# A change to a kernel

A Trainium2 kernel in Tile. Each change is traced through the code before it is run; then its result is given, and at the end why.

## The inputs

The reference program's inputs, by name, type and shape:

~~~text
L0_attn_x: float32 [2, 2048, 256]
L0_attn_w_qkv: float32 [768, 256]
L0_attn_b_qkv: float32 [768]
L0_attn_w_o: float32 [256, 256]
L0_attn_b_o: float32 [256]
L0_ffn_W_Q: float32 [256, 256]
L0_ffn_W_K: float32 [256, 256]
L0_ffn_W_O: float32 [256, 256]
L0_ffn_W_inv: float32 [256, 256]
L0_ffn_V_fwd: float32 [8, 256, 64]
L0_ffn_W_fwd: float32 [8, 256, 64]
L0_ffn_U_fwd: float32 [8, 256, 64]
L0_ffn_b_fwd: float32 [8, 256]
L0_ffn_V_inv: float32 [8, 256, 64]
L0_ffn_W_inv_exp: float32 [8, 256, 64]
L0_ffn_U_inv: float32 [8, 256, 64]
L0_ffn_b_inv: float32 [8, 256]
L0_ffn_router_w1: float32 [256, 256]
L0_ffn_router_b1: float32 [256]
L0_ffn_router_w2: float32 [8, 256]
L0_ffn_router_b2: float32 [8]
L0_ffn_alpha_bi: float32 []
L0_ffn_expert_bias: float32 [8]
L1_attn_w_qkv: float32 [256, 768]
L1_attn_b_qkv: float32 [768]
L1_attn_w_out: float32 [256, 256]
L1_attn_b_out: float32 [256]
L1_ffn_weight: float32 [256, 256]
L1_ffn_gate_w: float32 [8, 256]
L1_ffn_lora_U: float32 [8, 16, 256]
L1_ffn_lora_V: float32 [8, 256, 16]
~~~

## The kernel

This version passes the check below. Parts that the changes do not touch are left out, as marked.

~~~python
from contextlib import ExitStack
import numpy as np
import concourse.bass as bass
import concourse.tile as tile
from concourse import mybir
from concourse._compat import with_exitstack
from concourse.masks import make_identity
F32 = mybir.dt.float32
I32 = mybir.dt.int32
AF = mybir.ActivationFunctionType
ALU = mybir.AluOpType
AX = mybir.AxisListType
PSUM = bass.MemoryType.PSUM
P = 128
D = 256
NC = D // P
H = 16
HD = D // H
NG = 4
HP = 32
HV = HD + 1
TB = 512
KE = 8
R0 = 64
R1 = 16
EPS = 1e-5
MASKED = -1e30
LOWEST = -3e38
@with_exitstack
def two_layers(ctx: ExitStack, tc: tile.TileContext, a, out):
    nc = tc.nc
    B, T = a["shape"]
    N = B * T
    NT = T // P
    NB = T // TB
    const = ctx.enter_context(tc.tile_pool(name="const", bufs=1))
    big = ctx.enter_context(tc.tile_pool(name="big", bufs=1))
    x = [big.tile([P, NC, T], F32, name=f"x{b}", tag=f"x{b}") for b in range(B)]
    xn = [big.tile([P, NC, T], F32, name=f"xn{b}", tag=f"xn{b}") for b in range(B)]
    gt = [big.tile([P, NC, T], F32, name=f"gt{b}", tag=f"gt{b}") for b in range(B)]
    def load_x(b, n):
        nc.sync.dma_start(
            out=x[b][:, :, bass.ts(n, TB)],
            in_=a["x"][:, bass.ds(b * T + n * TB, TB)].rearrange("(c p) n -> p c n", p=P),
        )
    ident = const.tile([P, P], F32, name="ident")
    make_identity(nc, ident)
    eps_t = const.tile([P, 1], F32, name="eps_t")
    nc.vector.memset(eps_t, EPS)
    def load(pool, name, shape, src, eng):
        t = pool.tile(shape, F32, name=name, tag=name)
        eng.dma_start(out=t, in_=src)
        return t
    def rows(ap):
        return ap.rearrange("(c p) m -> p c m", p=P)
    wat = ctx.enter_context(tc.tile_pool(name="wat", bufs=1))
    def weight(l, kind, issue=lambda i: i):
        t = wat.tile([P, NC, D], F32, name=f"w{kind}{l}", tag=f"w{kind}")
        issue(nc.sync.dma_start(out=t, in_=rows(a[f"w{kind}{l}"])))
        return t
    def biases(l):
        return {b: load(wat, f"{b}{l}", [P, NC], a[f"{b}{l}"], nc.sync) for b in ("bq", "bk", "bo", "bv")}
    def whole_bias(A, ps):
        for oc in range(NC):
            for c in range(NC):
                nc.tensor.matmul(
                    ps[:, oc : oc + 1], A["o"][:, c, bass.ts(oc, P)], A["bv"][:, c : c + 1],
                    start=(c == 0), stop=(c == NC - 1),
                )
        nc.vector.tensor_tensor(A["bo"], A["bo"], ps[:, :NC], ALU.add)
    QT = TB // P
    def factors(f, mv, issue=lambda i: i):
        issue(nc.scalar.activation(f[:, 0, :], mv[:, :, 1], AF.Sqrt, bias=eps_t))
        nc.vector.reciprocal(f[:, 0, :], f[:, 0, :])
        nc.vector.scalar_tensor_tensor(f[:, 1, :], mv[:, :, 0], -1.0, f[:, 0, :], ALU.mult, ALU.mult)
    def resting(b, n, half):
        return xn[b][:, half, bass.ts(n, TB)].rearrange("p (t d) -> p t d", d=D)
    def norm_there(b, n, half, bank, tmp, mv, copy, issue=lambda i: i):
        H2 = QT // 2
        xt = bank().rearrange("p (t d) -> p t d", d=D)
        for t in range(H2):
            for c in range(NC):
                i = nc.tensor.transpose(
                    xt[:, t, bass.ts(c, P)], x[b][:, c, bass.ds(n * TB + (half * H2 + t) * P, P)], ident
                )
                if t + c == 0:
# ... lines 87 to 89 left out
        st = tmp.tile([P, H2, 6], F32, name="st2", tag="st2", bufs=1)
# ... lines 91 to 94 left out
    def norm_apply(b, n, f):
        for t in range(QT):
            rest = resting(b, n, t // 2)[:, t % 2, :]
            if t % 2:
                nc.scalar.activation(rest, rest, AF.Identity, scale=f[:, 0, t : t + 1], bias=f[:, 1, t : t + 1])
            else:
                nc.vector.tensor_scalar(rest, rest, f[:, 0, t : t + 1], f[:, 1, t : t + 1], ALU.mult, ALU.add)
    def norm_back(b, n, bank):
        xb = [bank() for _ in range(NC)]
        for c in range(NC):
            for t in range(QT):
                nc.tensor.transpose(
                    xb[c][:, bass.ts(t, P)], resting(b, n, t // 2)[:, t % 2, bass.ts(c, P)], ident
                )
        for c in range(NC):
            (nc.scalar.copy, nc.vector.tensor_copy)[c](xn[b][:, c, bass.ts(n, TB)], xb[c])
    def layer_norms(blocks, tmp, ps, between=lambda r: None):
        def go(b, n):
            xt = ps.tile([P, QT, D], F32, name="xt", tag="xt")
            st = tmp.tile([P, QT, 6], F32, name="st", tag="st")
            mv = tmp.tile([P, QT, 2], F32, name="mv", tag="mv")
            for t in range(QT):
                for c in range(NC):
                    nc.tensor.transpose(xt[:, t, bass.ts(c, P)], x[b][:, c, bass.ds(n * TB + t * P, P)], ident)
            for t in range(QT):
                nc.vector.bn_stats(st[:, t, :], xt[:, t, :])
            for t in range(QT):
                nc.vector.bn_aggr(mv[:, t, :], st[:, t, :])
            f = tmp.tile([P, 2, QT], F32, name="f", tag="f")
            factors(f, mv)
            return b, n, xt, f
        def back(b, n, xt, f):
            xc = tmp.tile([P, QT, D], F32, name="xc", tag="xc")
            for t in range(QT):
                nc.scalar.activation(
                    xc[:, t, :], xt[:, t, :], AF.Identity, scale=f[:, 0, t : t + 1], bias=f[:, 1, t : t + 1]
                )
            xb = ps.tile([P, NC, TB], F32, name="xb", tag="xb", bufs=1)
            for c in range(NC):
                for t in range(QT):
                    nc.tensor.transpose(xb[:, c, bass.ts(t, P)], xc[:, t, bass.ts(c, P)], ident)
            for c in range(NC):
                (nc.scalar.copy, nc.vector.tensor_copy)[c](xn[b][:, c, bass.ts(n, TB)], xb[:, c, :])
        held = None
        for r in range(len(blocks) + 1):
            first = go(*blocks[r]) if r < len(blocks) else None
            if held:
                back(*held)
            held = first
            between(r)
    def softmax8(pool, lg, groups, name):
        mx = pool.tile([P, groups], F32, name=f"mx_{name}", tag=f"mx_{name}")
        nc.vector.tensor_reduce(mx, lg, AX.X, ALU.max)
        nc.vector.tensor_tensor(lg, lg, mx[:, :, None].to_broadcast([P, groups, KE]), ALU.subtract)
        nc.scalar.activation(lg, lg, AF.Exp)
        rec = pool.tile([P, groups], F32, name=f"rec_{name}", tag=f"rec_{name}")
        nc.vector.tensor_reduce(mx, lg, AX.X, ALU.add)
        nc.vector.reciprocal(rec, mx)
        return rec
    qd = ctx.enter_context(tc.tile_pool(name="qd", bufs=1, space=bass.MemoryType.DRAM)).tile(
        [2, B, H, HP, T], F32, name="qd"
    )
    with tc.tile_pool(name="fw", bufs=1) as fw:
        FV = fw.tile([P, NC, 2 * KE * R0], F32, name="FV")
        FW = fw.tile([P, NC, 2 * KE * R0], F32, name="FW")
        RW = fw.tile([P, NC, 2 * D], F32, name="RW")
        UO = fw.tile([P, 2 * KE * R0 // P, D], F32, name="UO")
        bO = fw.tile([HP + 2 * KE, D], F32, name="bO")
        twice = [slice(r * HP, r * HP + 2 * KE) for r in range(NC)]
        HK = KE * R0
        with tc.tile_pool(name="raw", bufs=1) as raw, tc.tile_pool(name="tn", bufs=2) as tn, tc.tile_pool(
            name="pn", bufs=2, space=PSUM
        ) as pn, tc.tile_pool(name="ps_f", bufs=2, space=PSUM) as ps_f:
# ... lines 168 to 185 left out
            bT = raw.tile([P, NC, HP + 2 * KE], F32, name="bT")
# ... lines 187 to 189 left out
            aq = raw.tile([P, NC, D], F32, name="aq")
            ak = raw.tile([P, NC, D], F32, name="ak")
            steps = []
            flip = [0]
            def product(dst, lT, m, rhs):
                def step(mc):
                    width = rhs.shape[-1]
                    mm = min(P, m - mc * P)
                    ps = ps_f.tile([P, TB], F32, name="psf", tag="psf")
                    for c in range(NC):
                        nc.tensor.matmul(
                            ps[:mm, :width], lT[:, c, mc * P : mc * P + mm], rhs[:, c, :],
                            start=(c == 0), stop=(c == NC - 1),
                        )
                    flip[0] ^= 1
                    (nc.scalar.copy if flip[0] else nc.vector.tensor_copy)(dst(mc), ps[:mm, :width])
                for mc in range((m + P - 1) // P):
                    steps.append(lambda mc=mc: step(mc))
            product(lambda m: aq[:, m, :], wiT, D, wq)
            product(lambda m: ak[:, m, :], wiT, D, wk)
# ... lines 210 to 217 left out
            def some(r):
                for _ in range(2):
                    if r and steps:
                        steps.pop(0)()
            layer_norms([(b, n) for b in range(B) for n in range(NB)], tn, pn, some)
            while steps:
                steps.pop(0)()
        gateT = wat.tile([P, NC, HP], F32, name="gateT")
# ... lines 226 to 228 left out
        w2 = fw.tile([P, NC, HP], F32, name="w2")
# ... lines 230 to 235 left out
        pos = fw.tile([P, B, NT], I32, name="pos")
        nc.gpsimd.iota(pos, pattern=[[0, B], [P, NT]], base=1, channel_multiplier=1)
        rn = fw.tile([P, B * NT], F32, name="rn")
        nc.vector.tensor_copy(rn, pos.rearrange("p b t -> p (b t)"))
# ... lines 240 to 243 left out
        ones = fw.tile([P, TB], F32, name="ones")
        nc.vector.memset(ones, 1.0)
        zeros = fw.tile([P, TB], F32, name="zeros")
        nc.vector.memset(zeros, 0.0)
        for b in range(B):
            for i, t in ((0, ones), (1, zeros)):
                for half in range(NC):
                    nc.sync.dma_start(
                        out=qd[i, b, bass.ts(half, H // NC), HD:, :], in_=t[:, None, :].to_broadcast([P, NB, TB])
                    )
        lg = fw.tile([P, B * NT, 2 * KE], F32, name="lg")
        NCH = 2 * HK // P
        with tc.tile_pool(name="pa", bufs=2, space=PSUM) as pa, tc.tile_pool(
            name="pa1", bufs=1, space=PSUM
        ) as pa1, tc.tile_pool(name="wd", bufs=1, space=bass.MemoryType.DRAM) as wdp:
            wd = [wdp.tile([2 * KE, T], F32, name=f"wd{b}", tag=f"wd{b}") for b in range(B)]
            def hidden(tr, b, n):
                cols = bass.ts(n, TB)
                hs = []
                for br in range(2):
                    h = tr.tile([P, NC, TB], F32, name="h", tag=f"h{br}")
                    for hc in range(NC):
                        ph = pa.tile([P, TB], F32, name="ph", tag="a", bufs=3)
# ... lines 267 to 271 left out
                        nc.scalar.activation(h[:, hc, :], ph, AF.Gelu, bias=b1[:, hc : hc + 1])
                    hs.append(h)
                return hs
            def logits(tr, b, n, hs):
                pl = pa1.tile([P, TB // 2], F32, name="pl", tag="s")
                for hc in range(NC):
                    for q in range(4):
                        nc.tensor.matmul(
                            pl[q * HP : (q + 1) * HP, :], w2[:, hc, :], hs[q % 2][:, hc, bass.ts(q // 2, TB // 2)],
                            start=(hc == 0), stop=(hc == NC - 1),
                        )
                sl = tr.tile([P, TB // 2], F32, name="sl", tag="sl")
                nc.vector.tensor_copy(sl, pl)
                return sl
            def tokens(b, n, sl):
                pt = pa.tile([P, 2, P], F32, name="plt", tag="y")
                for i in range(2):
                    nc.tensor.transpose(pt[:, i, :], sl[:, bass.ts(i, P)], ident)
                t0 = (b * NB + n) * (TB // P)
                for i in range(2):
                    nc.vector.tensor_tensor(
                        lg[:, t0 + i : t0 + TB // P : 2, :].rearrange("p h (r k) -> p h r k", k=KE),
                        pt[:, i, :].rearrange("p (h r w) -> p h r w", h=2, r=2)[:, :, :, :KE],
                        b2[:, None, None, :].to_broadcast([P, 2, 2, KE]), ALU.add,
                    )
            def weights(tr, b):
                G = NT * 2
                lgv = lg[:, b * NT : (b + 1) * NT, :].rearrange("p t (r k) -> p (t r) k", k=KE)
                rec = softmax8(tr, lgv, G, "r")
                recv = rec.rearrange("p (t r) -> p t r", r=2)
                rnb = rn[:, b * NT : (b + 1) * NT]
                nc.vector.tensor_tensor(recv, recv, rnb[:, :, None].to_broadcast([P, NT, 2]), ALU.mult)
                nc.vector.tensor_scalar(recv[:, :, 1], recv[:, :, 1], alpha, None, ALU.mult)
                nc.vector.tensor_tensor(lgv, lgv, rec[:, :, None].to_broadcast([P, G, KE]), ALU.mult)
            def turned(pool, b):
                for n in range(NB):
                    pw = pa1.tile([2 * KE, TB], F32, name="pw", tag="s")
                    for t in range(TB // P):
                        nc.tensor.transpose(pw[:, bass.ts(t, P)], lg[:, (b * NB + n) * (TB // P) + t, :], ident)
                    wo = pool.tile([2 * KE, TB], F32, name="wo", tag="wo", bufs=2)
                    nc.scalar.copy(wo, pw)
                    nc.sync.dma_start(out=wd[b][:, bass.ts(n, TB)], in_=wo)
            with tc.tile_pool(name="tr", bufs=2) as tr:
# ... lines 315 to 328 left out
                whole_bias(A0, pa1.tile([P, TB], F32, name="pbias", tag="s"))
            with tc.tile_pool(name="ta", bufs=2) as ta:
                for b in range(B):
                    prev = None
                    for n in range(NB):
                        cols = bass.ts(n, TB)
                        cum = ta.tile([P, NC, TB], F32, name="cum", tag="cum")
                        for c in range(NC):
                            first = 0.0 if prev is None else prev[:, c, TB - 1 : TB]
                            nc.vector.tensor_tensor_scan(
                                cum[:, c, :], ones, xn[b][:, c, cols], first, ALU.mult, ALU.add
                            )
                        prev = cum
                        wT = ta.tile([HP + 2 * KE, TB], F32, name="wT", tag="wT")
                        for r in twice:
                            nc.sync.dma_start(out=wT[r, :], in_=wd[b][:, cols])
                        po = [pa1.tile([P, TB], F32, name=f"po{oc}", tag=f"o{oc}") for oc in range(NC)]
                        def gather(ch, pr):
                            for oc in range(NC):
                                nc.tensor.matmul(
                                    po[oc], UO[:, ch, bass.ts(oc, P)], pr, start=(ch == 0), stop=False
                                )
                        held = None
                        for ch in range(NCH):
                            we = ta.tile([P, TB], F32, name="we", tag="we", bufs=8)
# ... lines 354 to 358 left out
                            px = pa.tile([P, TB], F32, name="px", tag="a", bufs=3)
                            py = pa.tile([P, TB], F32, name="py", tag="y")
                            for c in range(NC):
                                nc.tensor.matmul(
                                    px, FV[:, c, bass.ts(ch, P)], xn[b][:, c, cols], start=(c == 0), stop=(c == NC - 1)
                                )
                            for c in range(NC):
                                nc.tensor.matmul(
                                    py, FW[:, c, bass.ts(ch, P)], cum[:, c, :], start=(c == 0), stop=(c == NC - 1)
                                )
                            xs = ta.tile([P, TB], F32, name="xs", tag="xs")
                            nc.vector.tensor_tensor(xs, we, px, ALU.mult)
                            pr = ta.tile([P, TB], F32, name="pr", tag="pr", bufs=3)
                            nc.vector.tensor_tensor(pr, xs, py, ALU.mult)
                            if held is not None:
                                gather(*held)
                            held = (ch, pr)
                        gather(*held)
                        for oc, r in enumerate(twice):
                            nc.tensor.matmul(po[oc], bO[r, bass.ts(oc, P)], wT[r, :], start=False, stop=True)
                        if b == 0 and n == 0:
                            turned(ta, 1)
                        for oc in range(NC):
                            nc.scalar.activation(gt[b][:, oc, cols], po[oc], AF.Silu)
                            up = ta.tile([P, TB], F32, name="up", tag="up")
                            nc.vector.scalar_tensor_tensor(
                                up, xn[b][:, oc, cols], A0["bo"][:, oc : oc + 1], gt[b][:, oc, cols], ALU.add, ALU.mult
                            )
                            nc.gpsimd.tensor_tensor(x[b][:, oc, cols], x[b][:, oc, cols], up, ALU.add)
    kq_jobs = [(n, i, hf) for n in range(NB) for i in range(2) for hf in range(NC)]
    def keys_queries(A, b, n, i, hf, bank, place):
        w, bias = ((A["k"], A["bk"]), (A["q"], A["bq"]))[i]
        ps = bank()
        for c in range(NC):
            nc.tensor.matmul(
                ps, w[:, c, bass.ts(hf, P)], xn[b][:, c, bass.ts(n, TB)], start=(c == 0), stop=(c == NC - 1)
            )
        sb = place()
        nc.scalar.activation(sb, ps, AF.Identity, bias=bias[:, hf : hf + 1])
        nc.sync.dma_start(out=qd[i, b, bass.ts(hf, H // NC), :HD, bass.ts(n, TB)], in_=sb)
    def attention(A, scale, local, final, start=None, projected=False):
        items = [(b, g, n) for b in range(B) for g in range(NG) for n in range(NB)]
        PAD = 64 if local else 0
        NV = NT + 1 if local else NT
        TT = TB // P
        U = TT // 2 if local else NT
        LEAD = 3
        DEL = 2 if local else 1
        with ExitStack() as st:
            pool = lambda name, bufs, **kw: st.enter_context(tc.tile_pool(name=name, bufs=bufs, **kw))
            kq, vp, dr = pool("kq", 1), pool("vp", 1), pool("dr", 1, space=bass.MemoryType.DRAM)
            vs = [vp.tile([P, NV, (H - 1) * HV + HP], F32, name=f"v{b}", tag=f"v{b}") for b in range(B)]
            qs = [kq.tile([P, T], F32, name=f"q{i}", tag=f"q{i}") for i in range(2)]
            ks = [kq.tile([P, T + 2 * PAD], F32, name=f"k{i}", tag=f"k{i}") for i in range(2)]
            ad = [dr.tile([NG, HP, TB], F32, name=f"ad{i}", tag=f"ad{i}") for i in range(3)]
            rd = [dr.tile([NG, TB], F32, name=f"rd{i}", tag=f"rd{i}") for i in range(3)]
            for t in vs:
                nc.gpsimd.memset(t, 1.0)
            if local:
                for k in ks:
                    nc.gpsimd.memset(k[:, :PAD], 0.0)
                    nc.gpsimd.memset(k[:, PAD + T :], 0.0)
                for v in vs:
                    nc.gpsimd.memset(v[:PAD, 0, :], 0.0)
                    nc.gpsimd.memset(v[PAD:, NV - 1, :], 0.0)
            def values(b, c, bank, copy):
                lo = c * P - PAD
                t0, t1 = max(lo, 0), min(lo + P, T)
                p0, p1 = t0 - lo, t1 - lo
                ps = bank()[:, :D]
                for dc in range(NC):
                    nc.tensor.matmul(
                        ps[p0:p1, :], xn[b][:, dc, t0:t1], A["v"][:, dc, :], start=(dc == 0), stop=(dc == NC - 1)
                    )
                copy(
                    vs[b][p0:p1, c, : H * HV].rearrange("p (h w) -> p h w", w=HV)[:, :, :HD],
                    ps[p0:p1, :].rearrange("p (h w) -> p h w", w=HD),
                )
            with tc.tile_pool(name="pj", bufs=4) as pj, tc.tile_pool(name="pp", bufs=6, space=PSUM) as pp:
                bank = lambda: pp.tile([P, TB], F32, name="pp", tag="pp")
                for job in () if projected else kq_jobs:
                    keys_queries(A, 0, *job, bank, lambda: pj.tile([P, TB], F32, name="sb", tag="sb"))
                for c in range(NV):
                    values(0, c, bank, nc.vector.tensor_copy)
            mp, op = pool("mp", 2), pool("op", 1)
            hp = [slice(j * HP, (j + 1) * HP) for j in range(NG)]
            ep = None if local else pool("ep", 8)
            pmax, pm = pool("pmax", 2, space=PSUM), pool("pexp", 4, space=PSUM)
            if local:
                mask = mp.tile([P, 2 * P], F32, name="mask", bufs=1)
                nc.vector.memset(mask, 0.0)
                nc.gpsimd.affine_select(
                    out=mask, in_=mask, compare_op=ALU.is_ge, fill=MASKED, base=0,
                    pattern=[[1, 2 * P]], channel_multiplier=-1,
                )
                nc.gpsimd.affine_select(
                    out=mask, in_=mask, compare_op=ALU.is_ge, fill=MASKED, base=P,
                    pattern=[[-1, 2 * P]], channel_multiplier=1,
                )
                efirst = xn[1].rearrange("p c t -> p (c t)").rearrange("p (i s c f) -> p i s c f", i=4, c=2, f=P)
                elast = op.tile([P, 2, 4, 2, P], F32, name="elast")
                ecount = [0]
                def exponentials():
                    r = ecount[0] % 6
                    ecount[0] += 1
                    return efirst[:, r] if r < 4 else elast[:, r - 4]
            def tiles(i):
                b, g, n = items[i]
                return qs[(b * NG + g) % 2], ks[(b * NG + g) % 2], vs[b]
            def fetch(bg, lo=0, hi=T):
                if bg >= B * NG:
                    return
                b, g = divmod(bg, NG)
                k0, k1 = max(lo - PAD, 0), (T if hi == T else hi - PAD)
                for i, t in ((1, qs[bg % 2]), (0, ks[bg % 2])):
                    to, s = (slice(lo, hi), slice(lo, hi)) if i else (slice(PAD + k0, PAD + k1), slice(k0, k1))
                    nc.sync.dma_start(out=t[:, to], in_=qd[i, b, bass.ts(g, NG), :, s].rearrange("h w t -> (h w) t"))
            def vcols(g, j):
                h = g * NG + j
                return slice(h * HV, h * HV + HP)
            part = {}
            def scores(second, first, es):
                pieces, tasks = [], []
                apart = second and first
                if second:
                    i, u = second
                    b, g, n = items[i]
                    q, k, _ = tiles(i)
                    if local:
                        qt = n * TT + 2 * u
                        segs = [
                            (P, 3 * P, bass.ts(qt + 1, P), bass.ds(qt * P, 2 * P)),
                            (0, P, bass.ts(qt, P), bass.ts(qt, P)),
                            (3 * P, 4 * P, bass.ts(qt + 2, P), bass.ts(qt + 1, P)),
                        ]
                    else:
                        segs = [(0, TB, bass.ts(u, P), bass.ts(n, TB))]
                    if local:
                        slots = [exponentials() for _ in range(2)]
                        for j in range(NG):
                            es[j] = slots[j // 2][:, 2 * (j % 2) : 2 * (j % 2) + 2].rearrange("p s c f -> p (s c f)")
                    else:
                        for j in range(NG):
                            es[j] = ep.tile([P, TB], F32, name="e", tag="e")
                    spare = None
                    for j in range(NG):
                        if not apart and j >= 2:
                            if spare is None:
                                spare = pmax.tile([P, 2, TB], F32, name="sk2", tag="sq")
                            t = spare[:, j - 2]
                        else:
                            t = pm.tile([P, TB], F32, name="sk", tag="m")
                        when = 2 * (j // 2) if apart else 0
                        for lo, hi, ks_, qs_ in segs:
                            pieces.append((when, t[:, lo:hi], k[hp[j], ks_], q[hp[j], qs_]))
                            when += 2 * (hi - lo) / TB
                        tasks.append((es[j], t))
                pairs = []
                if first:
                    i1, u1 = first
                    b1, g1, n1 = items[i1]
                    q1, k1, _ = tiles(i1)
                    if i1 not in part:
                        part[i1] = (
                            mp.tile([P, NG, TT], F32, name="mx", tag="mx"),
                            None if local else mp.tile([P, NG, TT, NB], F32, name="part", tag="part"),
                        )
                    mx, pt = part[i1]
                    for pair in ((2, 3), (0, 1)):
                        sq = pmax.tile([P, 2, TB], F32, name="sq", tag="sq")
                        pairs.append((pair, sq))
                        for d, j in enumerate(pair):
                            when = (2, 2, 0, 0)[j] if apart else 0
                            if local:
                                for t in range(2):
                                    qt, lo, hi = reach(n1, u1, t)
                                    pieces.append((
                                        when + t, sq[:, d, t * 2 * P + lo : t * 2 * P + hi],
                                        q1[hp[j], bass.ts(qt, P)], k1[hp[j], qt * P + lo : qt * P + hi],
                                    ))
                            else:
                                t, kb = divmod(u1, NB)
                                pieces.append((
                                    when, sq[:, d], q1[hp[j], bass.ds(n1 * TB + t * P, P)], k1[hp[j], bass.ts(kb, TB)]
                                ))
                for _, o, lhs, rhs in sorted(pieces, key=lambda x_: x_[0]):
                    nc.tensor.matmul(o, lhs, rhs, start=True, stop=True)
                for pair, sq in pairs:
                    if local:
                        for d, j in enumerate(pair):
                            for t in range(2):
                                qt, lo, hi = reach(n1, u1, t)
                                seen = mp.tile([P, 2 * P], F32, name="seen", tag="seen")
                                nc.vector.tensor_tensor_reduce(
                                    seen[:, lo:hi], sq[:, d, t * 2 * P + lo : t * 2 * P + hi], mask[:, lo:hi],
                                    1.0, LOWEST, ALU.add, ALU.max, mx[:, j, 2 * u1 + t : 2 * u1 + t + 1],
                                )
                    else:
                        nc.vector.tensor_reduce(pt[:, pair[0] : pair[1] + 1, t, kb], sq, AX.X, ALU.max)
                if first and not local and u1 == U - 1:
                    nc.vector.tensor_reduce(mx, pt, AX.X, ALU.max)
                for r, (e, t) in enumerate(tasks):
                    nc.scalar.activation(e, t, AF.Exp, scale=scale)
                if second and local:
                    for e in slots[::-1]:
                        for c, sign in ((0, -1), (1, 1)):
                            nc.gpsimd.affine_select(
                                out=e[:, :, c, :], in_=e[:, :, c, :], compare_op=ALU.is_ge, fill=0.0, base=0,
                                pattern=[[0, 4], [sign, P]], channel_multiplier=-sign,
                            )
            def reach(n, u, t):
                qt = n * TT + 2 * u + t
                return qt, (PAD if qt == 0 else 0), (2 * P - PAD if qt == NT - 1 else 2 * P)
            pin = tc.keep_in_program_order
            def place_max(i):
                b, g, n = items[i]
                q = tiles(i)[0]
                mx, _ = part.pop(i)
                ps = pm.tile([NG * TT, P], F32, name="pmx", tag="m")
                nc.tensor.transpose(ps, mx.rearrange("p j t -> p (j t)"), ident)
                row = mp.tile([NG * TT, P], F32, name="row", tag="row", bufs=2 if local else 1)
                if local:
                    pin(nc.scalar.activation(row, ps, AF.Copy, scale=-1.0))
                else:
                    nc.vector.tensor_scalar(row, ps, -1.0, None, ALU.mult)
                pin((nc.scalar if local else nc.sync).dma_start(
                    out=q[HD:P:HP, bass.ts(n, TB)].rearrange("j (t c) -> j t c", c=P), in_=row
                ))
            held = []
            avs = {}
            def weigh(i, u, es):
                b, g, n = items[i]
                if u == 0:
                    avs[i] = op.tile([P, TB], F32, name="av", tag="av", bufs=3 if local else 2)
                acc = pm.tile([P, TB], F32, name="acc", tag="m")
                if local:
                    qt = n * TT + 2 * u
                    parts = ((0, 0, P, qt), (0, P, 3 * P, qt + 1), (P, 3 * P, 4 * P, qt + 2))
                else:
                    parts = ((0, 0, TB, u),)
                for r, (o, lo, hi, kt) in enumerate(parts):
                    for j in range(NG):
                        nc.tensor.matmul(
                            acc[hp[j], o : o + hi - lo], vs[b][:, kt, vcols(g, j)], es[j][:, lo:hi],
                            start=(r == 0), stop=(r == len(parts) - 1), skip_group_check=local,
                        )
                if local:
                    nc.scalar.copy(avs[i][:, bass.ts(u, 2 * P)], acc[:, : 2 * P])
                elif i * U + u >= len(items) * U - U - LEAD and u:
                    nc.vector.tensor_tensor(avs[i], avs[i], acc, ALU.add)
                elif u == 0:
                    nc.scalar.copy(avs[i], acc)
                else:
                    more = op.tile([P, TB], F32, name="more", tag="more", bufs=2)
                    nc.scalar.copy(more, acc)
                    nc.gpsimd.tensor_tensor(avs[i], avs[i], more, ALU.add)
            def together(b, g, n):
                lo = g % 2 * NG * HD
                return xn[0 if local else b][lo : lo + NG * HD, g // 2, bass.ts(n, TB)]
            divs = {}
            def away(i):
                pin(nc.sync.dma_start(out=ad[i % 3].rearrange("j w f -> (j w) f"), in_=avs.pop(i)))
            def flat(d):
                return d.rearrange("j (r e) -> r j e", r=P // NG)
            def compact(i):
                divs[i] = op.tile([P, NG * TB // P], F32, name="dn", tag="dn", bufs=3)
                pin(nc.sync.dma_start(out=divs[i], in_=flat(ad[i % 3][:, HD, :])))
                pin(nc.sync.dma_start(out=together(*items[i]), in_=ad[i % 3][:, :HD, :].rearrange("j d f -> d j f")))
            def invert(i):
                pin(nc.vector.reciprocal(divs[i], divs[i]))
            def write(i):
                pin(nc.sync.dma_start(out=flat(rd[i % 3]), in_=divs[i]))
            def spread(i):
                lo = items[i][1] % 2 * NG * HD
                recb = op.tile([P, TB], F32, name="recb", tag="recb", bufs=2)
                divs[i] = recb[lo : lo + NG * HD, :]
                pin(nc.sync.dma_start(out=divs[i], in_=rd[i % 3][None, :, :].to_broadcast([HD, NG, TB])))
            def divide(i):
                b, g, n = items[i]
                pin(
                    (nc.vector if local and i % 2 else nc.gpsimd).tensor_tensor(together(b, g, n), together(b, g, n), divs.pop(i), ALU.mult)
                )
            def last_there(i):
                av = avs.pop(i)
                ps = pm.tile([P, TT, NG, HP], F32, name="tr", tag="m")
                for t in range(TT):
                    nc.tensor.transpose(ps[:, t].rearrange("p j w -> p (j w)"), av[:, bass.ts(t, P)], ident)
                rec = op.tile([P, TT, NG], F32, name="dn", tag="dn", bufs=3)
                o = divs[i] = op.tile([P, TT, HD, NG], F32, name="over", tag="recb", bufs=2)
                nc.vector.reciprocal(rec, ps[:, :, :, HD])
                nc.vector.tensor_tensor(
                    o.rearrange("p t d j -> p t j d"), ps[:, :, :, :HD],
                    rec[:, :, :, None].to_broadcast([P, TT, NG, HD]), ALU.mult,
                )
            def last_back(i):
                b, g, n = items[i]
                lo = g % 2 * NG * HD
                o = divs.pop(i).rearrange("p t d j -> p t (d j)")
                ps = pm.tile([P, TB], F32, name="of", tag="m")[lo : lo + NG * HD, :]
                for t in range(TT):
                    nc.tensor.matmul(ps[:, bass.ts(t, P)], o[:, t], ident, start=True, stop=True)
                nc.scalar.copy(together(b, g, n), ps)
            def project(i, oc):
                b, g, n = items[i]
                cols = bass.ts(n, TB)
                pr = pm.tile([P, TB], F32, name="pr", tag="m")
# ... lines 665 to 669 left out
                up = op.tile([P, TB], F32, name="upd", tag="upd", bufs=2 if local else 1)
                nc.vector.tensor_tensor(up, gt[b][:, oc, cols], pr, ALU.mult)
                ends = final and i == len(items) - 1
                (nc.vector if ends else nc.gpsimd).tensor_tensor(x[b][:, oc, cols], x[b][:, oc, cols], up, ALU.add)
                if ends:
                    nc.sync.dma_start(out=out[bass.ts(oc, P), bass.ds(b * T + n * TB, TB)], in_=x[b][:, oc, cols])
                elif final and oc == NC - 1:
                    nc.sync.dma_start(
                        out=out[:, bass.ds(b * T + n * TB, TB)].rearrange("(c p) n -> p c n", p=P),
                        in_=x[b][:, :, cols],
                    )
            total = len(items) * U
            after = {}
            def at(s, f, *args):
                after.setdefault(s, []).append((f, args))
            for i, (b, g, n) in enumerate(items):
                at(i * U - LEAD, place_max, i)
                end = (i + 1) * U
# ... lines 688 to 695 left out
                if g == NG - 1:
                    for oc in range(NC):
                        at(end + DEL + hops[-1] + oc, project, i, oc)
                if local and n == NB // 2 - 1:
                    at(end, fetch, b * NG + g + 2, 0, T // 2)
                if n == NB - 1:
# ... lines 702 to 704 left out
            if not local:
                single = lambda: pm.tile([P, TB], F32, name="xb", tag="m")
                mv = op.tile([P, NT, 2], F32, name="mv", tag="mv")
                nf = op.tile([P, 2, NT], F32, name="nf", tag="nf")
                tile_of = lambda n: slice(n * QT, (n + 1) * QT)
                logit = {}
                def back(n):
                    norm_back(0, n, single)
                    logit[n] = ep.tile([P, TB], F32, name="sl", tag="e")[:, :P]
# ... lines 714 to 744 left out
            bank = lambda: pm.tile([P, TB], F32, name="pp", tag="m")
            turn = [0]
            def place():
                turn[0] += 1
                if local:
                    return elast.rearrange("p i s c f -> p (i s c f)")[:, bass.ts(turn[0] % 4, TB)]
                return ep.tile([P, TB], F32, name="sb", tag="e")
            jobs = []
# ... lines 753 to 758 left out
            for s in range(-(U + LEAD), max(after) + 1):
                s1 = s + U + LEAD
                es = {}
                scores(divmod(s, U) if 0 <= s < total else None, divmod(s1, U) if s1 < total else None, es)
                if s < 0:
                    left = count * -(s + 1) // (U + LEAD)
                    while len(jobs) > left:
                        jobs.pop(0)()
                if 0 <= s < total:
                    held.append((s, es))
                if held and held[0][0] <= s - DEL:
                    s0, es = held.pop(0)
                    weigh(*divmod(s0, U), es)
                for f, args in after.get(s, []):
                    f(*args)
    lg1 = wat.tile([P, B * NT, KE], F32, name="lg1")
    def gates(pl, sl, b, n):
        for c in range(NC):
            for t in range(TB // P):
                nc.tensor.matmul(
                    pl[t * HP : (t + 1) * HP, :], gateT[:, c, :], xn[b][:, c, bass.ds(n * TB + t * P, P)],
                    start=(c == 0), stop=(c == NC - 1),
                )
        nc.vector.tensor_copy(sl, pl)
    def tokens(pt, sl, b, n):
        nc.tensor.transpose(pt, sl, ident)
        t0 = (b * NB + n) * (TB // P)
        nc.vector.tensor_copy(lg1[:, t0 : t0 + TB // P, :], pt.rearrange("p (t w) -> p t w", w=HP)[:, :, :KE])
    def normalized(pool, b):
        lgb = lg1[:, b * NT : (b + 1) * NT, :]
        rec = softmax8(pool, lgb, NT, "g")
        nc.vector.tensor_scalar(rec, rec, 1.0 / R1, None, ALU.mult)
        nc.vector.tensor_tensor(lgb, lgb, rec[:, :, None].to_broadcast([P, NT, KE]), ALU.mult)
    A1 = {}
    def second_weights():
        pin = tc.keep_in_program_order
        A1.update({k: weight(1, k, pin) for k in "qkv"})
    attention(A0, 1.0 / float(np.sqrt(D)), False, False, second_weights)
    A1.update(o=weight(1, "o"), **B1)
    with tc.tile_pool(name="gw", bufs=1) as gw, tc.tile_pool(name="tb", bufs=2) as tb, tc.tile_pool(
        name="gdp", bufs=1, space=bass.MemoryType.DRAM
    ) as gdp:
        lU = load(gw, "lU", [P, NC, KE * R1], rows(a["lUT"]), nc.scalar)
        lV = load(gw, "lV", [KE * R1, D], a["lVT"], nc.scalar)
        gd = [gdp.tile([KE, T], F32, name=f"gd{b}", tag=f"gd{b}") for b in range(B)]
        ge = [gw.tile([P, T], F32, name=f"ge{b}", tag=f"ge{b}") for b in range(B)]
        def turned(pool, b):
            for n in range(NB):
                pw = pool.tile([KE, TB], F32, name="pw1", tag="s")
                for t in range(TB // P):
                    nc.tensor.transpose(pw[:, bass.ts(t, P)], lg1[:, (b * NB + n) * (TB // P) + t, :], ident)
                gT = tb.tile([KE, TB], F32, name="gT", tag="gT")
                nc.scalar.copy(gT, pw)
                nc.sync.dma_start(out=gd[b][:, bass.ts(n, TB)], in_=gT)
            for n in range(NB):
                cols = bass.ts(n, TB)
                nc.sync.dma_start(out=ge[b][:, cols], in_=gd[b][None, :, cols].to_broadcast([R1, KE, TB]))
        def experts(b, n):
            cols = bass.ts(n, TB)
            pt = pl.tile([P, TB], F32, name="pt", tag="a", bufs=1)
            for c in range(NC):
                nc.tensor.matmul(pt, lU[:, c, :], xn[b][:, c, cols], start=(c == 0), stop=(c == NC - 1))
            po = [pl.tile([P, TB], F32, name=f"po1{oc}", tag="o", bufs=4) for oc in range(NC)]
# ... lines 822 to 826 left out
            def rest():
                tg = tb.tile([P, TB], F32, name="tg", tag="tg")
                nc.vector.tensor_tensor(tg, ge[b][:, cols], pt, ALU.mult)
                for oc in range(NC):
                    i = nc.tensor.matmul(po[oc], lV[:, bass.ts(oc, P)], tg, start=False, stop=True)
                    if oc == 0:
                        tc.keep_in_program_order(i)
                    gs = gt[b][:, oc, cols]
                    nc.scalar.activation(gs, po[oc], AF.Silu)
                    nc.vector.scalar_tensor_tensor(
                        x[b][:, oc, cols], gs, A1["bo"][:, oc : oc + 1], x[b][:, oc, cols], ALU.mult, ALU.add
                    )
            return rest
        with tc.tile_pool(name="pl", bufs=1, space=PSUM) as pl:
            bank = lambda: pl.tile([P, TB], F32, name="xb", tag="l", bufs=2)
            small = lambda: pl.tile([P, TB], F32, name="s", tag="s")[:, :P]
            mv = gw.tile([P, NT, 2], F32, name="mv1")
            nf = gw.tile([P, 2, NT], F32, name="nf1")
            tile_of = lambda n: slice(n * QT, (n + 1) * QT)
            two = lambda r: slice(2 * r * QT, 2 * (r + 1) * QT)
            sl = {}
            def there(n):
                for half in range(2):
                    norm_there(1, n, half, bank, tb, mv[:, tile_of(n), :], nc.scalar.copy)
            def logits(n):
                sl[n] = tb.tile([P, P], F32, name="sl", tag="sl")
                gates(small(), sl[n], 1, n)
            jobs = list(kq_jobs)
            def project(count):
                for _ in range(count):
                    keys_queries(
                        A1, 0, *jobs.pop(0), lambda: pl.tile([P, TB], F32, name="pp", tag="o", bufs=4),
                        lambda: tb.tile([P, TB], F32, name="sb", tag="sb", bufs=3),
                    )
# ... lines 861 to 904 left out
def _attn_arrays(l, wq, wk, wv, bq, bk, bv, wo_t, bo):
    apart = lambda m: m.reshape(NG, NG, HD, -1).transpose(0, 2, 1, 3).reshape(m.shape)
    cols = lambda v: np.asarray(v).reshape(NC, P).T
    return {
        f"wq{l}": wq,
        f"wk{l}": wk,
        f"wv{l}": wv,
        f"wo{l}": apart(np.asarray(wo_t).T),
        f"bq{l}": cols(bq),
        f"bk{l}": cols(bk),
        f"bv{l}": cols(apart(np.asarray(bv))),
        f"bo{l}": cols(bo),
    }
def _layout(i):
    i = {k: np.asarray(v) for k, v in i.items()}
    B, T, _ = i["L0_attn_x"].shape
# ... lines 921 to 949 left out
    }
    return {k: np.ascontiguousarray(v) for k, v in arrays.items()}, B, T
def kernel(**inputs):
    import concourse.bacc as bacc
# ... lines 954 to 956 left out
    a = {
        k: nc.dram_tensor(f"in_{k}", v.shape, mybir.dt.from_np(v.dtype), kind="ExternalInput").ap()
        for k, v in arrays.items()
    }
    out = nc.dram_tensor("out_0", (D, B * T), F32, kind="ExternalOutput").ap()
    with tile.TileContext(nc) as tc:
        two_layers(tc, {**a, "shape": (B, T)}, out)
    r = run_bass_kernel_spmd(nc, [{f"in_{k}": v for k, v in arrays.items()}], core_ids=[0])
    return np.ascontiguousarray(r.results[0]["out_0"].T).reshape(B, T, D)
~~~

## The check

Each version is built for the chip and then run in the instruction-level simulator with its race detector on. The run must end, and the outputs must be finite and agree with the reference within bounds. A version can fail by a data race, a semaphore race, a deadlock, NaN or inf, wrong values, a read of memory that it has not written, or a refusal by the build. The simulator fills memory that was never written with NaN and refuses most reads of bytes that still belong to an earlier tile. Tile gives a tile its slot at its first write; tiles of one tag take their slots in the order in which the code first writes them, while other ready work may be reordered; a deadlock over slots is found when the kernel is built. The race detector takes semaphore waits and drains, with what follows from them, as order. Queue order serves between TensorE's matmuls and transposes, except in the row-tile case below; on another engine it does not order a compute instruction's write after an earlier compute instruction's read, whatever the distance. It also counts as data races, when nothing orders them, two engines on one PSUM bank and 32-partition quadrant, reads included; two matmuls from different row tiles of one tiling mode into one bank and quadrant; and two Pool instructions in which different Q7 cores both read or both write the same 16 partitions, the cores being counted from each operand's start partition. A wait on an engine's compute instruction covers its earlier compute instructions. Most reads of SBUF or PSUM bytes last written under another tensor's name are refused, padding included.

## Change 1, to the kernel above

~~~diff
--- before.py
+++ after.py
@@ -403,6 +403,7 @@
         TT = TB // P
         U = TT // 2 if local else NT
         LEAD = 3
+        SPAN = 1.5 if local else 2
         DEL = 2 if local else 1
         with ExitStack() as st:
             pool = lambda name, bufs, **kw: st.enter_context(tc.tile_pool(name=name, bufs=bufs, **kw))
@@ -442,19 +443,27 @@
                     values(0, c, bank, nc.vector.tensor_copy)
             mp, op = pool("mp", 2), pool("op", 1)
             hp = [slice(j * HP, (j + 1) * HP) for j in range(NG)]
+            halves = [slice(sub * P // 2, (sub + 1) * P // 2) for sub in range(2)]
+            RC = P + 2 * PAD // 2
             ep = None if local else pool("ep", 8)
             pmax, pm = pool("pmax", 2, space=PSUM), pool("pexp", 4, space=PSUM)
             if local:
-                mask = mp.tile([P, 2 * P], F32, name="mask", bufs=1)
-                nc.vector.memset(mask, 0.0)
+                reach = mp.tile([P, 2 * P], F32, name="reach", bufs=1)
+                nc.vector.memset(reach, 0.0)
                 nc.gpsimd.affine_select(
-                    out=mask, in_=mask, compare_op=ALU.is_ge, fill=MASKED, base=0,
+                    out=reach, in_=reach, compare_op=ALU.is_ge, fill=MASKED, base=0,
                     pattern=[[1, 2 * P]], channel_multiplier=-1,
                 )
                 nc.gpsimd.affine_select(
-                    out=mask, in_=mask, compare_op=ALU.is_ge, fill=MASKED, base=P,
+                    out=reach, in_=reach, compare_op=ALU.is_ge, fill=MASKED, base=P,
                     pattern=[[-1, 2 * P]], channel_multiplier=1,
                 )
+                mask = mp.tile([P, 3, RC], F32, name="mask", bufs=1)
+                for m in range(3):
+                    for sub, p in enumerate(halves):
+                        nc.vector.tensor_copy(mask[p, m, :], reach[p, sub * PAD : sub * PAD + RC])
+                nc.vector.memset(mask[halves[0], 1, :PAD], MASKED)
+                nc.vector.memset(mask[halves[1], 2, RC - PAD :], MASKED)
                 efirst = xn[1].rearrange("p c t -> p (c t)").rearrange("p (i s c f) -> p i s c f", i=4, c=2, f=P)
                 elast = op.tile([P, 2, 4, 2, P], F32, name="elast")
                 ecount = [0]
@@ -487,12 +496,16 @@
                     if local:
                         qt = n * TT + 2 * u
                         segs = [
-                            (P, 3 * P, bass.ts(qt + 1, P), bass.ds(qt * P, 2 * P)),
-                            (0, P, bass.ts(qt, P), bass.ts(qt, P)),
-                            (3 * P, 4 * P, bass.ts(qt + 2, P), bass.ts(qt + 1, P)),
+                            (sub, o + lo, o + hi, bass.ds((qt + kt) * P + sub * PAD, PAD), bass.ds(q0 + lo, hi - lo))
+                            for kt, o, q0, spans in (
+                                (1, P, qt * P, ((0, 3 * PAD), (PAD, 4 * PAD))),
+                                (0, 0, qt * P, ((0, PAD), (0, 2 * PAD))),
+                                (2, 3 * P, (qt + 1) * P, ((0, 2 * PAD), (PAD, 2 * PAD))),
+                            )
+                            for sub, (lo, hi) in enumerate(spans)
                         ]
                     else:
-                        segs = [(0, TB, bass.ts(u, P), bass.ts(n, TB))]
+                        segs = [(None, 0, TB, bass.ts(u, P), bass.ts(n, TB))]
                     if local:
                         slots = [exponentials() for _ in range(2)]
                         for j in range(NG):
@@ -508,10 +521,11 @@
                             t = spare[:, j - 2]
                         else:
                             t = pm.tile([P, TB], F32, name="sk", tag="m")
-                        when = 2 * (j // 2) if apart else 0
-                        for lo, hi, ks_, qs_ in segs:
-                            pieces.append((when, t[:, lo:hi], k[hp[j], ks_], q[hp[j], qs_]))
-                            when += 2 * (hi - lo) / TB
+                        when = [SPAN * (j // 2) if apart else 0] * 2
+                        for sub, lo, hi, ks_, qs_ in segs:
+                            o = t[:, lo:hi] if sub is None else t[halves[sub], lo:hi]
+                            pieces.append((when[sub or 0], o, k[hp[j], ks_], q[hp[j], qs_]))
+                            when[sub or 0] += 2 * (hi - lo) / TB
                         tasks.append((es[j], t))
                 pairs = []
                 if first:
@@ -528,14 +542,15 @@
                         sq = pmax.tile([P, 2, TB], F32, name="sq", tag="sq")
                         pairs.append((pair, sq))
                         for d, j in enumerate(pair):
-                            when = (2, 2, 0, 0)[j] if apart else 0
+                            when = (SPAN, SPAN, 0, 0)[j] if apart else 0
                             if local:
                                 for t in range(2):
-                                    qt, lo, hi = reach(n1, u1, t)
-                                    pieces.append((
-                                        when + t, sq[:, d, t * 2 * P + lo : t * 2 * P + hi],
-                                        q1[hp[j], bass.ts(qt, P)], k1[hp[j], qt * P + lo : qt * P + hi],
-                                    ))
+                                    for sub in range(2):
+                                        q0 = (n1 * TT + 2 * u1 + t) * P + sub * PAD
+                                        pieces.append((
+                                            when + t * SPAN / 2, sq[halves[sub], d, bass.ts(t, RC)],
+                                            q1[hp[j], bass.ds(q0, PAD)], k1[hp[j], bass.ds(q0, RC)],
+                                        ))
                             else:
                                 t, kb = divmod(u1, NB)
                                 pieces.append((
@@ -547,10 +562,10 @@
                     if local:
                         for d, j in enumerate(pair):
                             for t in range(2):
-                                qt, lo, hi = reach(n1, u1, t)
-                                seen = mp.tile([P, 2 * P], F32, name="seen", tag="seen")
+                                qt = n1 * TT + 2 * u1 + t
+                                seen = mp.tile([P, RC], F32, name="seen", tag="seen")
                                 nc.vector.tensor_tensor_reduce(
-                                    seen[:, lo:hi], sq[:, d, t * 2 * P + lo : t * 2 * P + hi], mask[:, lo:hi],
+                                    seen, sq[:, d, bass.ts(t, RC)], mask[:, (qt == 0) + 2 * (qt == NT - 1), :],
                                     1.0, LOWEST, ALU.add, ALU.max, mx[:, j, 2 * u1 + t : 2 * u1 + t + 1],
                                 )
                     else:
@@ -566,9 +581,6 @@
                                 out=e[:, :, c, :], in_=e[:, :, c, :], compare_op=ALU.is_ge, fill=0.0, base=0,
                                 pattern=[[0, 4], [sign, P]], channel_multiplier=-sign,
                             )
-            def reach(n, u, t):
-                qt = n * TT + 2 * u + t
-                return qt, (PAD if qt == 0 else 0), (2 * P - PAD if qt == NT - 1 else 2 * P)
             pin = tc.keep_in_program_order
             def place_max(i):
                 b, g, n = items[i]
~~~

### Trace

1. Hunks in order.
- `SPAN = 1.5 if local else 2`: a new constant for the issue-order key `when`.
- `halves` = partitions 0:64 and 64:128; `RC = P + 2 * PAD // 2` = 192 for local. The old `mask` becomes `reach` [128, 256]; a new `mask` [128, 3, 192] in pool `mp` is filled by six copies and two memsets.
- `segs`: three full-height segments become six half-height ones; they address the `sk` tiles (tag `m`) and `spare` (tag `sq`).
- The second-pass `pieces` write `t[halves[sub], lo:hi]`; `when` is kept per half.
- The first-pass `pieces` write `sq[halves[sub], d, bass.ts(t, RC)]`.
- `seen` becomes [128, 192]; the reduce reads `sq[:, d, bass.ts(t, RC)]` and one of three mask planes.
- The function `reach` is removed.

2. Does the non-local call change? SPAN is 2, `sub` is None, `o = t[:, 0:512]`, `when[0]` starts at `2 * (j // 2)`. The pieces and their keys equal the old ones. The mask block sits under `if local`.

3. Does the name `reach` clash? Both calls `reach(n1, u1, t)` and the definition go in the same diff. In the printed lines the name now means only the tile.

4. The mask. `reach[p, f]` keeps 0 where f − p ≥ 0 and 128 + p − f ≥ 0, and is `MASKED` elsewhere. The memset writes all 256 columns first. For sub 0 the copy reads `reach[0:64, 0:192]`; for sub 1 `reach[64:128, 64:256]`. Both are in bounds, and source and destination start on the same partition. All three planes are written on both halves before the two memsets. For p = 64 + r, mask column c is f = c + 64, kept for r ≤ c ≤ r + 128: the same band as on the lower half. Plane 1 (qt = 0) masks columns 0:64 on the lower half, which are the padding `k[:, :PAD]`; the upper half starts at key column 64, real data. Plane 2 (qt = NT − 1) masks columns 128:192 on the upper half: q0 = T − 64, key columns T + 64 to T + 128, the right padding. The mask is right. It takes 2304 bytes a partition, and each `seen` slot shrinks by 256.

5. First-pass bounds and coverage. The last piece reads `k1[hp[j], T-64 : T+128]`, inside the width T + 128, and the padding is memset to 0. `sq[:, d]` gets columns 0:192 (t = 0) and 192:384 (t = 1) on both halves; 384 × 4 = 1536 bytes, inside one 2 KiB bank. The reduce reads exactly those columns on 128 partitions. Every byte it reads is written under the name `sq`.

6. Operand legality. Each matmul has 32 rows at `hp[j]`, 64 stationary columns, and an output that starts at partition 0 or 64. The Trainium skill, "TensorE: Matmul & The Clock Gate", states that the tile position follows the operands' start partitions at 0/32/64/96. These starts are among them. The widest output is 192 columns.

7. Row tiles against banks. Head j uses row tile j. Its second-pass output is its own `sk` tile or `spare[:, j - 2]`, one bank each; its first-pass output is `sq[:, d]`, bank d of a two-bank tile. Each bank receives one row tile only. The two halves of a bank are different quadrants. Every matmul has `start=True, stop=True`, so nothing accumulates. No bank conflict arises among these matmuls.

8. Second-pass coverage, by hand for qt = 0, in a tile of 512 columns:
- kt = 1, o = 128: sub 0 writes `t[0:64, 128:320]`; sub 1 writes `t[64:128, 192:384]`.
- kt = 0, o = 0: sub 0 writes `t[0:64, 0:64]`; sub 1 writes `t[64:128, 0:128]`.
- kt = 2, o = 384: sub 0 writes `t[0:64, 384:512]`; sub 1 writes `t[64:128, 448:512]`.
The lower half holds 0:64, 128:320, 384:512, which is 384 columns; 64:128 and 320:384 are not written. The upper half holds 0:128, 192:384, 448:512; 128:192 and 384:448 are not written. The column ranges do not depend on qt, so a middle unit and the last unit have the same four holes of 64 × 64. The old segments covered 0:128, 128:384 and 384:512 on all partitions.

9. Who reads the holes? The unchanged line `nc.scalar.activation(e, t, AF.Exp, scale=scale)` takes `t` whole, as stored by `tasks.append((es[j], t))`: 128 partitions by 512 columns. Between `pm.tile([P, TB], F32, name="sk", tag="m")` and this activation, only the six matmuls write `t`. No memset or other write covers the holes.

10. Does the later `affine_select` with `fill=0.0` close this? In `e[:, :, 0, :]` it keeps p ≥ f, so partitions 0:64 lose columns 64:128, which is the first hole; 320:384 is the c = 0 block of the second segment, also lost. In `e[:, :, 1, :]` it keeps f ≥ p, so partitions 64:128 lose 128:192 and 384:448. The holes match the zeroed triangles, so the values used by `weigh` would be right. The select acts on `e` after the Exp, though; the Exp has already read the holes in PSUM.

11. What do the holes hold? The Trainium skill, "PSUM — Partial Sum Buffer", states that `first_mm` clears bits and not data, so unwritten bytes of the bank keep their old contents. The four banks of `pm` are shared by `sk`, `acc`, `pmx`, `pp`, `pr` and `tr`, among others, and before this pool the banks served, among others, `pp` in the projection pool and the earlier attention. At s = 0, `apart` is true and all four heads take new `sk` tiles. Their holes were last written under an earlier tile, or never. The simulator refuses the Exp's read of bytes that still belong to an earlier tile, so the first Exp of the local attention, j = 0 at s = 0, stops there. Every later `sk` and `spare` tile has the same holes.

12. Slots and order. With `apart`, heads 2 and 3 of the first pass and heads 0 and 1 of the second start at key 0; the others start at 1.5. Each second-pass half advances by 2 × width / 512 and totals 1.5, which matches SPAN. First writes go `sk` 0, 1, then 2, 3, and `sq` (2, 3), then (0, 1), as before. The number of tiles per tag is unchanged, so no new cycle over slots appears.

13. The new key reads. The widest first-pass read ends at key column (qt + 2) × 128, as the old `hi = 2 * P` did; at the edges the reads now include the padding, which the Pool memsets write under the name `k0` or `k1` and which Tile orders before the matmul. The `fetch` schedule for `n == NB - 1` is partly left out and is not guessed at.

14. Weighing. The mask, the first pass, the bank use and the slots hold. One fault stands: the whole-tile Exp reads four 64 × 64 blocks that no matmul of this tile writes, on every unit and every schedule. Steps s < 0 run only the first pass, which is fully covered, so the fault is met at s = 0 of the local attention. A NaN from those bytes would come after the refused read. The forecast is a refused read of PSUM bytes that belong to an earlier tile.

Verdict before the run: it reads memory that it has not written, or goes out of bounds (chance of passing: 6 in 100).

### Result

The version read memory that it had not written, or went out of bounds.

~~~text
RuntimeError: Attempt to read data for psum tensor sk_20689 (id: 4081) accessed memory that's potentially conflicting with
  - pp_20502 (line 757, id: 4055)
  - pp_20672 (line 757, id: 4077)
~~~

## Trying a fix

Steps 8 to 11 found this fault. `sk_20689` is the PSUM tile that the whole-tile Exp reads; `pp_20502` and `pp_20672` are earlier tag `m` tenants, both from line 757, the `bank` lambda over `pm`. Finite writes to its four holes, and to those of `spare`, must precede Exp.

~~~diff
--- before.py
+++ after.py
@@ -574,4 +574,8 @@
                     nc.vector.tensor_reduce(mx, pt, AX.X, ALU.max)
                 for r, (e, t) in enumerate(tasks):
+                    if local:
+                        for sub, p in enumerate(halves):
+                            hole = t[p, :].rearrange("p (s w) -> p s w", s=2)
+                            nc.vector.memset(hole[:, :, (sub + 1) * PAD : (sub + 2) * PAD], 0.0)
                     nc.scalar.activation(e, t, AF.Exp, scale=scale)
                 if second and local:
~~~

The lower memset writes columns 64:128 and 320:384, the upper one 128:192 and 384:448: exactly the holes. Exp turns them into 1, and the existing select makes them zero, also in `elast`. The memsets follow the matmuls, so first writes and slot counts stay. The new risk is VectorE beside TensorE or ScalarE on one bank; Tile orders those accesses. A fault hidden behind the refused read, in the mask or order, seems less likely. Chance of passing: 85 in 100.

The patched version passed the check.

The run confirms that writing the holes before the Exp suffices for the check; the patched version was not run on a chip. It removes the refused read and keeps the half-height matmuls, at two more VectorE writes that each local Exp waits for. The cause's "must precede Exp" is too strong: Exp could instead read only the written columns, if the holes of `elast` were written once.

## Why change 1 failed

The check's own rule decides: most reads of bytes last written under another tensor's name are refused, and this Exp's read is one of them. Before the change, the three full-height segments covered all 512 columns on all partitions and protected the whole-tile Exp.

The Trainium skill, "PSUM — Partial Sum Buffer", states that unwritten bytes keep their old data and stay readable. The select later replaces the holes' values, so likely only the checker objects, and the patch likely only quiets it: the values that `weigh` reads would be the same without the memsets. Neither version was run on a chip.

The trace in hindsight. Steps 8 and 9 decided it; the four 64 × 64 holes and the 384 columns a half recount correctly. Step 14 is false in "Steps s < 0 run only the first pass": s = −5 to −1 can also run `jobs.pop(0)()`, and `place_max` runs at s = −3 and −1. Those jobs, whose list is filled in left-out lines, likely wrote the named `pp` tiles. The result settles step 11's "earlier tile, or never" for the tile that it names: earlier `pp` tiles. Its "j = 0 at s = 0" fits but is not named by the message. In the patched version the holes hold 0 before Exp. Step 13 left the `fetch` schedule to left-out lines.

To carry over. When matmuls are trimmed to skip blocks that a later select zeroes, list the written columns per partition half of the PSUM tile and compare them with the range that the next reader takes. A fill applied after the Exp does not cover the Exp's own read.
